# Second layer's combine chain: sum kept in the gather buffer, and the pipeline-fill steps moved from Pool to the Vector engine

A Trainium2 kernel in raw Bass, reviewed for correctness before it was run.

## The reference

~~~python
import numpy as np
import jax
import jax.numpy as jnp
def _softmax(x, axis=-1):
    return jax.nn.softmax(x, axis=axis)
def _gelu(x):
    return jax.nn.gelu(x, approximate=True)
def _silu(x):
    return jax.nn.silu(x)
def _sigmoid(x):
    return jax.nn.sigmoid(x)
def _layernorm(x, axis=-1, eps=1e-05):
    m = jnp.mean(x, axis=axis, keepdims=True)
    v = jnp.var(x, axis=axis, keepdims=True)
    return (x - m) / jnp.sqrt(v + eps)
def _scatter_add(tgt, idx, src, axis=0):
    return tgt.at[idx].add(src)
def _segment_sum(src, seg, n):
    return jax.ops.segment_sum(src, seg, n)
kernel_name = 'mk_hybrid_d1_jaxref_r8_485be2'
def setup_inputs(seed: int=0):
    np.random.seed(seed)
    _w = jnp.asarray
    def _L0_attn_a_setup():
        import jax, jax.numpy as jnp
        import numpy as np
        import math
        N_HEADS = 8
        def _head_dirs():
            t = np.array([[(i >> 2 & 1) * 2 - 1, (i >> 1 & 1) * 2 - 1, (i & 1) * 2 - 1] for i in range(8)], dtype=np.float32)
            return jnp.asarray(t / np.sqrt(3.0, dtype=np.float32))
        key = jax.random.key(seed)
        k1, k2, k3, k4 = jax.random.split(key, 4)
        B, T, C = (2, 256, 128)
        x = jax.random.normal(k1, (B, T, C), dtype=jnp.float32)
        w_qkv = jax.random.normal(k2, (C, 3 * C), dtype=jnp.float32) * (1.0 / math.sqrt(C))
        w_out = jax.random.normal(k3, (C, C), dtype=jnp.float32) * (1.0 / math.sqrt(C))
        head_scales = jax.random.normal(k4, (N_HEADS,), dtype=jnp.float32) * 0.1
        return {'x': x, 'w_qkv': w_qkv, 'w_out': w_out, 'head_scales': head_scales}
    _L0_attn_a_in = _L0_attn_a_setup()
    def _L0_attn_b_setup():
        import jax, jax.numpy as jnp
        import numpy as np
        NUM_HEADS = 16
        key = jax.random.key(seed)
        kx, kq, kk, kv = jax.random.split(key, 4)
        N, S, D = (2, 512, 128)
        scale = 1.0 / np.sqrt(D)
        x = jax.random.normal(kx, (N, S, D), dtype=jnp.float32)
        Wq = jax.random.normal(kq, (D, D), dtype=jnp.float32) * scale
        Wk = jax.random.normal(kk, (D, D), dtype=jnp.float32) * scale
        Wv = jax.random.normal(kv, (D, D), dtype=jnp.float32) * scale
        return {'x': x, 'Wq': Wq, 'Wk': Wk, 'Wv': Wv}
    _L0_attn_b_in = _L0_attn_b_setup()
    def _L0_ffn_setup():
        import jax, jax.numpy as jnp
        import numpy as np
        B, S, D, F, E = (2, 256, 128, 512, 8)
        LN_EPS = 1e-05
        def _layer_norm(x, gamma, beta):
            mu = jnp.mean(x, axis=-1, keepdims=True)
            var = jnp.mean(jnp.square(x - mu), axis=-1, keepdims=True)
            return (x - mu) * jax.lax.rsqrt(var + LN_EPS) * gamma + beta
        key = jax.random.key(seed)
        ks = jax.random.split(key, 8)
        def xavier(k, shape):
            fan_in, fan_out = (shape[-1], shape[-2])
            a = jnp.sqrt(6.0 / (fan_in + fan_out))
            return jax.random.uniform(k, shape, jnp.float32, -a, a)
        return {'tgt': jax.random.normal(ks[0], (B, S, D), jnp.float32), 'Wr': xavier(ks[1], (E, D)), 'br': jnp.zeros((E,), jnp.float32), 'W1': xavier(ks[2], (E, F, D)), 'b1': jnp.zeros((E, F), jnp.float32), 'W2': xavier(ks[3], (E, D, F)), 'b2': jnp.zeros((E, D), jnp.float32), 'gamma': jnp.ones((D,), jnp.float32), 'beta': jnp.zeros((D,), jnp.float32)}
    _L0_ffn_in = _L0_ffn_setup()
    _d = {'L0_attn_a_x': _L0_attn_a_in['x'], 'L0_attn_a_w_qkv': _L0_attn_a_in['w_qkv'], 'L0_attn_a_w_out': _L0_attn_a_in['w_out'], 'L0_attn_a_head_scales': _L0_attn_a_in['head_scales'], 'L0_attn_b_Wq': _L0_attn_b_in['Wq'], 'L0_attn_b_Wk': _L0_attn_b_in['Wk'], 'L0_attn_b_Wv': _L0_attn_b_in['Wv'], 'L0_ffn_Wr': _L0_ffn_in['Wr'], 'L0_ffn_br': _L0_ffn_in['br'], 'L0_ffn_W1': _L0_ffn_in['W1'], 'L0_ffn_b1': _L0_ffn_in['b1'], 'L0_ffn_W2': _L0_ffn_in['W2'], 'L0_ffn_b2': _L0_ffn_in['b2'], 'L0_ffn_gamma': _L0_ffn_in['gamma'], 'L0_ffn_beta': _L0_ffn_in['beta']}
    _x0 = _d['L0_attn_a_x']
    _d['L0_attn_a_x'] = jax.random.normal(jax.random.fold_in(jax.random.key(seed), 1), (16, 256, 128), dtype=_x0.dtype)
    del _x0
    return _d
def reference(L0_attn_a_x, L0_attn_a_w_qkv, L0_attn_a_w_out, L0_attn_a_head_scales, L0_attn_b_Wq, L0_attn_b_Wk, L0_attn_b_Wv, L0_ffn_Wr, L0_ffn_br, L0_ffn_W1, L0_ffn_b1, L0_ffn_W2, L0_ffn_b2, L0_ffn_gamma, L0_ffn_beta):
    def _L0_attn_a_ref(x, w_qkv, w_out, head_scales):
        import jax, jax.numpy as jnp
        import numpy as np
        import math
        N_HEADS = 8
        def _head_dirs():
            t = np.array([[(i >> 2 & 1) * 2 - 1, (i >> 1 & 1) * 2 - 1, (i & 1) * 2 - 1] for i in range(8)], dtype=np.float32)
            return jnp.asarray(t / np.sqrt(3.0, dtype=np.float32))
        B, T, C = x.shape
        H = N_HEADS
        hd = C // H
        scale = 1.0 / math.sqrt(hd)
        dirs = _head_dirs()
        qkv = (x @ w_qkv).reshape(B, T, 3, H, hd)
        q = jnp.transpose(qkv[:, :, 0], (0, 2, 1, 3))
        k = jnp.transpose(qkv[:, :, 1], (0, 2, 1, 3))
        v = jnp.transpose(qkv[:, :, 2], (0, 2, 1, 3))
        scores = jnp.einsum('bhqd,bhkd->bhqk', q, k) * scale
        causal = jnp.tril(jnp.ones((T, T), dtype=bool))
        scores = jnp.where(causal[None, None], scores, -jnp.inf)
        q_proj = jnp.einsum('bhtd,hd->bht', q[..., :3], dirs)
        k_proj = jnp.einsum('bhtd,hd->bht', k[..., :3], dirs)
        geo = q_proj[..., :, None] * k_proj[..., None, :]
        scores = scores + head_scales[None, :, None, None] * geo
        attn = jax.nn.softmax(scores, axis=-1)
        out = jnp.einsum('bhqk,bhkd->bqhd', attn, v).reshape(B, T, C)
        return out @ w_out
    def _L0_attn_b_ref(x, Wq, Wk, Wv):
        import jax, jax.numpy as jnp
        import numpy as np
        NUM_HEADS = 16
        N, S, D = x.shape
        H = NUM_HEADS
        hd = D // H
        q = (x @ Wq.T).reshape(N, S, H, hd).transpose(0, 2, 1, 3)
        k = (x @ Wk.T).reshape(N, S, H, hd).transpose(0, 2, 1, 3)
        v = (x @ Wv.T).reshape(N, S, H, hd).transpose(0, 2, 1, 3)
        energy = jnp.einsum('nhqd,nhkd->nhqk', q, k)
        attn = jax.nn.softmax(energy / jnp.sqrt(jnp.float32(hd)), axis=3)
        out = jnp.einsum('nhql,nhld->nhqd', attn, v)
        return out.transpose(0, 2, 1, 3).reshape(N, S, D)
    def _L0_ffn_ref(tgt, Wr, br, W1, b1, W2, b2, gamma, beta):
        import jax, jax.numpy as jnp
        import numpy as np
        B, S, D, F, E = (2, 256, 128, 512, 8)
        LN_EPS = 1e-05
        def _layer_norm(x, gamma, beta):
            mu = jnp.mean(x, axis=-1, keepdims=True)
            var = jnp.mean(jnp.square(x - mu), axis=-1, keepdims=True)
            return (x - mu) * jax.lax.rsqrt(var + LN_EPS) * gamma + beta
        logits = jnp.einsum('bsd,ed->bse', tgt, Wr) + br
        top_v, top_i = jax.lax.top_k(logits, 2)
        top_w = jax.nn.softmax(top_v, axis=-1)
        n_exp = logits.shape[-1]
        router_w = jnp.sum(jax.nn.one_hot(top_i, n_exp, dtype=top_w.dtype) * top_w[..., None], axis=-2)
        h = jnp.einsum('bsd,efd->bsef', tgt, W1) + b1
        h = jax.nn.relu(h)
        o = jnp.einsum('bsef,edf->bsed', h, W2) + b2
        tgt2 = jnp.einsum('bsed,bse->bsd', o, router_w)
        return _layer_norm(tgt + tgt2, gamma, beta)
    x = L0_attn_a_x
    x = x + _L0_attn_a_ref(_layernorm(x, axis=-1), L0_attn_a_w_qkv, L0_attn_a_w_out, L0_attn_a_head_scales)
    x = x + _L0_ffn_ref(_layernorm(x, axis=-1), L0_ffn_Wr, L0_ffn_br, L0_ffn_W1, L0_ffn_b1, L0_ffn_W2, L0_ffn_b2, L0_ffn_gamma, L0_ffn_beta)
    x = x + _L0_attn_b_ref(_layernorm(x, axis=-1), L0_attn_b_Wq, L0_attn_b_Wk, L0_attn_b_Wv)
    x = x + _L0_ffn_ref(_layernorm(x, axis=-1), L0_ffn_Wr, L0_ffn_br, L0_ffn_W1, L0_ffn_b1, L0_ffn_W2, L0_ffn_b2, L0_ffn_gamma, L0_ffn_beta)
    return x
_drawn_inputs = setup_inputs
def setup_inputs(seed=0):
    import zlib
    import numpy as np
    out = dict(_drawn_inputs(seed))
    spreads = {'L0_ffn_br': (0.0, 0.1),
     'L0_ffn_b1': (0.0, 0.1),
     'L0_ffn_b2': (0.0, 0.1),
     'L0_ffn_gamma': (1.0, 0.2),
     'L0_ffn_beta': (0.0, 0.1)}
    factors = {}
    for name, (base, spread) in spreads.items():
        noise = np.random.default_rng([zlib.crc32(name.encode()), seed]).standard_normal(out[name].shape)
        drawn = base * np.exp(spread * noise) if base else spread * noise
        out[name] = jnp.asarray(drawn.astype(out[name].dtype))
    for name, factor in factors.items():
        out[name] = (out[name] * factor).astype(out[name].dtype)
    return out
~~~

## The kernel before

This version passed the check below.

Parts that the change does not touch are left out, as marked.

~~~python
from contextlib import ExitStack
import numpy as np
import concourse.bass as bass
from concourse import mybir
F32 = mybir.dt.float32
BF16 = mybir.dt.bfloat16
I32 = mybir.dt.int32
U32 = mybir.dt.uint32
ACT = mybir.ActivationFunctionType
ALU = mybir.AluOpType
AX = mybir.AxisListType
P = 128
B = 16
T = 256
QC = T // P
NT = B * QC
F = 512
FC = F // P
E = 8
TILE = 256
NJ = (2 * B * T + E * (TILE - 1)) // TILE
SLOTS = 3
WCOLS = F + FC * P + FC + 1
EPS = 1e-5
MASKED = -1.0e30
PIPE = 8
RING = 3
REGION = B * T + TILE
SPARE = NJ - 2 * B * T // TILE
ROW = P + 2
PAIRS = 2 * B * T
COMBINE, NORM, PROJECT, STACK, MAXIMA, EXPS, LAST = range(7)
OUTPUT, ROUTE, SEND = (7, 6), (8, 7), 8
STAGES = 9
FIRST = 3
STAGES_OF = (PIPE, PIPE + 1)
assert NJ % SLOTS == 0
BANK = [dict(mxT=0, oT=1, lnT=0, tT=0, qk=1, lg=0, v=0, onT=0, pr=0, rank=0),
        dict(mxT=0, lnT=0, v=0, qk=1, tT=0, lg=0, oT=0, oT2=1, rank=1)]
LAYERS = [
# ... lines 41 to 62 left out
class Waiting:
    def __init__(self, engine, semaphore):
        self.engine, self.semaphore = engine, semaphore
    def wait_ge(self, name, n, apart=False):
        if isinstance(n, At):
            assert n.c >= 1, (name, n.a, n.c)
            n = val(n)
            if apart:
                n = self.engine.to_reg(n)
                self.engine.wait_ge(self.semaphore("consts_made"), 1)
            self.engine.wait_ge(self.semaphore(name), n)
        elif n > 0:
            self.engine.wait_ge(self.semaphore(name), n)
# ... lines 76 to 86 left out
def build(nc, x_in, w_a, w_o, wq_t, w_b, hs_in, wr, br, wall, gamma, beta, consts, counts, id_in, pads, out):
    with ExitStack() as ctx:
        def sb(name, shape, dt=F32):
            return ctx.enter_context(nc.sbuf_tensor(name, shape, dt))
        def pb(name):
            return ctx.enter_context(nc.psum_tensor(name, [P, 512], F32))
        scr = [nc.dram_tensor(f"scr{i}", (2, 3, P, T), BF16).ap() for i in range(RING)]
        xs = nc.dram_tensor("xs", (E * REGION + SPARE * TILE, ROW), F32).ap()
        ys = nc.dram_tensor("ys", (PAIRS + (E + SPARE) * TILE, P), F32).ap()
# ... lines 96 to 169 left out
        yt = sb("yt", [P, SLOTS, QC, P])
        yg = sb("yg", [P, RING, 2, QC, P])
        r = sb("r", [P, RING, QC, P])
        pS = [pb("score0"), pb("score1")]
# ... lines 174 to 179 left out
        def s_(name):
            if name not in sems:
                sems[name] = ctx.enter_context(nc.semaphore(name))
            return sems[name]
        for name in """consts_in x_in proj_in weights_in bf_made consts_made filled wq_ps wq_made ones_set spare_in
            c_sum c_add c_stats1 c_stats c_eps c_rstd c_bias c_norm c_gam c_bet c_x
            n_stats1 n_stats n_eps n_rstd n_bias ln_ready lnT_ps lnT_sb qk_ps part1 less1 part2 less2 part3 v_ps v_sb
            max_ps max_read mxT_ps m_hi m_lo exp_ps exp_done av_done o_sb oT_ps rden_done on_done onT_ps onT_sb
            pr_ps x_ready t_stats1 t_stats t_eps t_rstd t_bias t_ready tT_ps tT_sb lg_ps lg_done mx8_done ix8_done
            ixf_done diff e_done oh_done ohb_done den_done w0_done w1_done rank_ps place_done rank_read pick_done
            placed_done index_done id_done chain tiles_known pads_in xT_ps xT_sb idw_done h_ps h_act h_dve y_ps
# ... lines 191 to 195 left out
        block = ctx.enter_context(nc.Block())
        def steps(eng, stages, step):
            for s in range(stages):
                step(s, s, [k for k in range(stages) if 0 <= s - k < B])
            with eng.engine.Fori(0, (B - stages) // RING) as i:
                for u in range(RING):
                    step(At(i, RING, stages + u), stages + u, list(range(stages)))
            for s in range(after_loop(stages), B + stages - 1):
                step(s, s, [k for k in range(stages) if 0 <= s - k < B])
        def after_loop(stages):
            return B - (B - stages) % RING
        def attention_steps(eng, li, step):
            early = 1 - li
            steps(eng, STAGES_OF[li], lambda s, m, on_: step(s + early, m + early, [k + early for k in on_]))
        def nth(b, slot, li):
            return (b - slot) // RING + 1 + li * len(range(slot, B, RING))
        def sent(b, slot, li):
            return nth(b, slot, li) * 64
        def tok(b):
            return ds(b * QC, QC)
        def tile_of(a, b, c):
            return a[:, ds(b * QC + c, 1), :].rearrange("p a d -> p (a d)")
        CN, LN, TN = 0, 1, 2
        def dve_stats(src, which, slot):
            for c in range(QC):
                ins = nc.vector.bn_stats(stats[:, which, c, :], src(c))
            return ins
        def dve_mean_var(which, slot):
            for c in range(QC):
                ins = nc.vector.bn_aggr(mv[:, which, slot, c, :], stats[:, which, c, :])
            return ins
        def dve_eps(dve, which, pre, v, slot):
            dve.wait_ge(pre + "_stats", v)
            nc.vector.tensor_scalar(rstd[:, which, slot, :, 0], mv[:, which, slot, :, 1], EPS, None, ALU.add)\
                .then_inc(s_(pre + "_eps"), 1)
        def pool_rstd(pool, which, pre, v, slot):
            pool.wait_ge(pre + "_eps", v)
            half = halfm[:, which, :] if isinstance(which, slice) else halfm[:, 0, :]
            nc.gpsimd.tensor_tensor(rstd[:, which, slot, :, 1], rstd[:, which, slot, :, 0], half, ALU.pow)\
                .then_inc(s_(pre + "_rstd"), 1)
        def dve_bias(dve, which, pre, v, slot):
            dve.wait_ge(pre + "_rstd", v)
            nc.vector.scalar_tensor_tensor(out=rstd[:, which, slot, :, 0], in0=mv[:, which, slot, :, 0], scalar=-1.0,
                                           in1=rstd[:, which, slot, :, 1], op0=ALU.mult, op1=ALU.mult)\
                .then_inc(s_(pre + "_bias"), 1)
        def act_normalise(act, src, dst, which, pre, v, slot):
            act.wait_ge(pre + "_bias", v)
            for c in range(QC):
                ins = nc.scalar.activation(dst(c), src(c), ACT.Identity, bias=rstd[:, which, slot, c, 0:1],
                                           scale=rstd[:, which, slot, c, 1:2])
            return ins
        def sp_results(sp, b, slot, li):
            sp.wait_ge("c_sum", B * li + b + 1 - RING, apart=True)
            for k in range(2):
                src = ys[ds(b * T + k * B * T, T), :].rearrange("(c p) d -> p c d", p=P)
                nc.sync.dma_start(yg[:, slot, k, :, :], src).then_inc(s_(f"y_in{slot}"), 16)
        def pool_sum(pool, b, slot, li):
            v = B * li + b + 1
            pool.wait_ge(f"y_in{slot}", nth(b, slot, li) * 32)
            pool.wait_ge("c_x", v - RING)
            nc.gpsimd.tensor_tensor(r[:, slot, :, :], yg[:, slot, 0, :, :], yg[:, slot, 1, :, :], ALU.add)\
                .then_inc(s_("c_sum"), 1)
        def add_input(eng, ops, b, slot, li):
            v = B * li + b + 1
            eng.wait_ge("c_sum", v)
            ops.tensor_tensor(r[:, slot, :, :], r[:, slot, :, :], t[:, tok(b), :], ALU.add)\
                .then_inc(s_("c_add"), 1)
        def scale(eng, ops, b, slot, li):
            eng.wait_ge("c_norm", B * li + b + 1)
            ops.tensor_tensor(r[:, slot, :, :], r[:, slot, :, :], gam[:, :, :], ALU.mult)\
                .then_inc(s_("c_gam"), 1)
        def shift_and_add(eng, ops, b, slot, li):
            v = B * li + b + 1
            eng.wait_ge("c_gam", v)
            ops.tensor_tensor(r[:, slot, :, :], r[:, slot, :, :], bet[:, :, :], ALU.add).then_inc(s_("c_bet"), 1)
            eng.wait_ge("c_bet", v)
            ops.tensor_tensor(x[:, tok(b), :], x[:, tok(b), :], r[:, slot, :, :], ALU.add).then_inc(s_("c_x"), 1)
        def counts_of(li):
            L0 = LAYERS[0]
            return B * L0["groups"] * L0["banks"] * li, B * L0["groups"] * li, 2 * B * li
        def names(li, s, m):
            b = [s - k for k in range(STAGES)]
            return b, [(m - k) % RING for k in range(STAGES)], [n + (B * li + 1) for n in b]
        def both_norms(li, b, V, on_):
            which = ([CN] if COMBINE in on_ and li else []) + ([LN] if NORM in on_ else [])
            return which and slice(which[0], which[-1] + 1), V[0] if li else V[1]
        def misc(li, name, n, rows=P, at=0):
            return pX[BANK[li][name]][0:rows, at:at + n]
        def act_attention(act, li):
            L = LAYERS[li]
            H, hd, G, NB = L["H"], L["hd"], L["groups"], L["banks"]
            e0, g0, o0 = counts_of(li)
            OUT, RTE = OUTPUT[li], ROUTE[li]
            def step(s, m, on_):
                b, sl, V = names(li, s, m)
                def exp(st, g, k):
                    if st not in on_:
                        return
                    if k == 0:
                        act.wait_ge("av_done", g0 + b[st] * G + g - 1)
                    act.wait_ge("exp_ps", e0 + (b[st] * G + g) * NB + k + 1)
                    nc.scalar.activation(prob[:, g % 2, k, :], pS[(g * NB + k) % 2][:, :], ACT.Exp)\
                        .then_inc(s_("exp_done"), 1)
                def results(st, half):
                    if st not in on_:
                        return
                    n = G // 2
                    act.wait_ge("av_done", g0 + b[st] * G + (half + 1) * n)
                    nc.scalar.copy(oT[:, sl[st], half * n:half * n + n, :],
                                   pO[half][:, 0:n * T].rearrange("p (a t) -> p a t", a=n)).then_inc(s_("o_sb"), 1)
                def part(i):
                    if PROJECT not in on_:
                        return
                    act.wait_ge(("qk_ps", "less1", "less2")[i], V[2])
# ... lines 310 to 314 left out
                def values():
                    if MAXIMA in on_:
                        act.wait_ge("v_ps", V[4])
                        nc.scalar.copy(vaug[:, sl[4], :, 0:H, 0:hd],
# ... lines 319 to 397 left out
        def stack_source(slot, li, a, first, n, by, copies):
            L = LAYERS[li]
# ... lines 400 to 403 left out
        def sp_attention(sp, li):
            L = LAYERS[li]
            H, hd, G, NB = L["H"], L["hd"], L["groups"], L["banks"]
            e0, g0, _ = counts_of(li)
            OUT, RTE = OUTPUT[li], ROUTE[li]
            def step(s, m, on_):
# ... lines 410 to 412 left out
                if EXPS in on_:
                    for i, made in enumerate(("m_hi", "m_lo")):
                        sp.wait_ge(made, V[EXPS], apart=True)
                        nc.sync.dma_start(qst[L["rows"] + i:L["rows"] + i + 1, sl[EXPS], 0:H, :],
                                     mparts[0:2 * H, sl[EXPS], i, :]).then_inc(s_(f"m_in{sl[EXPS]}"), 16)
                if STACK in on_:
                    i3 = sl[3]
                    sp.wait_ge(f"scr_w{i3}", 16 * nth(b[3], i3, li), apart=True)
                    sp.wait_ge("exp_ps", e0 + (b[3] - RING + 1) * G * NB, apart=True)
                    if isinstance(s, int) and s < STACK + RING:
                        sp.wait_ge("ones_set", 1 + li)
                    at = [0, 0]
                    for a, first, n, by, copies in L["stack"]:
# ... lines 426 to 430 left out
                if RTE in on_:
                    sp.wait_ge("t_ready", V[RTE], apart=True)
                    nc.sync.dma_start(t[:, tok(b[RTE]), :], row[:, sl[RTE], :, 0, 0:P])\
                        .then_inc(s_(f"t_cp{sl[RTE]}"), 16)
                    nc.sync.dma_start(row[:, sl[RTE], :, 1, 0:P], row[:, sl[RTE], :, 0, 0:P])\
                        .then_inc(s_(f"t_cp{sl[RTE]}"), 16)
                if PROJECT in on_:
                    i2 = sl[2]
                    sp.wait_ge("part3", V[2], apart=True)
                    if not isinstance(s, int) or b[2] >= RING:
                        sp.wait_ge(f"st_in{i2}", stacked(b[2] - RING, i2, li), apart=True)
                    nc.sync.dma_start(scr[i2].rearrange("a s p t -> p (a s) t"),
                                 parts[:, i2, :, :, :].rearrange("p a s t -> p (a s) t"))\
                        .then_inc(s_(f"scr_w{i2}"), 16)
            attention_steps(sp, li, step)
        def pe_attention(pe, li):
            L = LAYERS[li]
            H, hd, G, NB, R = L["H"], L["hd"], L["groups"], L["banks"], L["rows"]
            e0, g0, o0 = counts_of(li)
            OUT, RTE = OUTPUT[li], ROUTE[li]
# ... lines 451 to 697 left out
        def dve_attention(dve, li):
            L = LAYERS[li]
            H, hd, G, NB = L["H"], L["hd"], L["groups"], L["banks"]
            e0, _, _ = counts_of(li)
            OUT, RTE = OUTPUT[li], ROUTE[li]
            TNS = (OUT, RTE)[li]
            def step(s, m, on_):
# ... lines 705 to 715 left out
                def norms(i):
# ... lines 717 to 720 left out
                    if i == -1 and NORM in on_:
                        if li:
                            dve.wait_ge("c_x", V[1] - B, apart=True)
                        else:
                            first = isinstance(s, int) and b[1] < FIRST
                            dve.wait_ge("x_in", 16 if first else 32, apart=True)
                        ins = dve_stats(lambda c: tile_of(x, b[1], c), LN, slot)
                        if not (COMBINE in on_ and li):
                            ins.then_inc(s_("n_stats1"), 1)
                    elif i == -1:
                        return
                    elif i == 0:
                        if COMBINE in on_ and li:
                            dve.wait_ge("c_add", b[0] + 1, apart=True)
                            dve_stats(lambda c: r[:, sl[0], c, :], CN, slot).then_inc(s_("n_stats1"), 1)
                    elif i == 1:
                        dve.wait_ge("n_stats1", v, apart=True)
                        for w in range(which.start, which.stop):
                            ins = dve_mean_var(w, slot)
                        ins.then_inc(s_("n_stats"), 1)
                    elif i == 2:
                        dve_eps(dve, which, "n", v, slot)
# ... lines 743 to 758 left out
                def choose(i):
# ... lines 760 to 762 left out
                    if i == 0:
# ... lines 764 to 766 left out
                        nc.vector.tensor_tensor(lg[:, slot, :, :],
                                                misc(li, "lg", QC * E).rearrange("p (c e) -> p c e", c=QC),
                                                brs[:, :, :], ALU.add).then_inc(s_("lg_done"), 1)
                    elif i == 1:
                        dve.wait_ge("lg_done", v, apart=True)
                        for c in range(QC):
                            ins = nc.vector.max(mx8[:, slot, c, :], lg[:, slot, c, :])
                        ins.then_inc(s_("mx8_done"), 1)
                    elif i == 2:
                        dve.wait_ge("mx8_done", v, apart=True)
                        for c in range(QC):
                            ins = nc.vector.max_index(ix8[:, slot, c, :], mx8[:, slot, c, :], lg[:, slot, c, :])
                        ins.then_inc(s_("ix8_done"), 1)
                        nc.vector.tensor_tensor(dv[:, slot, 0, :], mx8[:, slot, :, 1], mx8[:, slot, :, 0],
                                                ALU.subtract).then_inc(s_("diff"), 1)
                    elif i == 3:
                        dve.wait_ge("ix8_done", v)
# ... lines 784 to 793 left out
                def send_to(i):
# ... lines 795 to 797 left out
                    if i == 0:
# ... lines 799 to 802 left out
                        nc.vector.tensor_tensor(place[:, :, :],
                                                misc(li, "rank", QC * E).rearrange("p (c e) -> p c e", c=QC),
                                                run[:, :].unsqueeze(1).to_broadcast([P, QC, E]), ALU.add)\
                            .then_inc(s_("place_done"), 1)
                        dve.wait_ge("den_done", v)
                        nc.vector.reciprocal(row[:, slot, :, 0, P + 1], dv[:, slot, 2, :]).then_inc(s_("w0_done"), 1)
                        dve.wait_ge("place_done", v)
                        nc.vector.tensor_tensor(run[:, :], misc(li, "rank", E, at=QC * E), run[:, :], ALU.add)\
                            .then_inc(s_("rank_read"), 1)
                        nc.vector.tensor_tensor(pick[:, :, :, :], oh[:, :, :, :],
                                                place[:, :, :].unsqueeze(2).to_broadcast([P, QC, 2, E]), ALU.mult)\
                            .then_inc(s_("pick_done"), 1)
                        dve.wait_ge("w0_done", v)
                        nc.vector.tensor_tensor(row[:, slot, :, 1, P + 1], row[:, slot, :, 0, P + 1],
                                                dv[:, slot, 1, :], ALU.mult).then_inc(s_("w1_done"), 1)
                        dve.wait_ge("pick_done", v)
                        nc.vector.tensor_reduce(placed[:, :, :], pick[:, :, :, :], axis=AX.X, op=ALU.add)\
                            .then_inc(s_("placed_done"), 1)
                    else:
                        dve.wait_ge("placed_done", v)
                        nc.vector.tensor_copy(index[:, slot, :, :], placed[:, :, :]).then_inc(s_("index_done"), 1)
                def shift(i):
                    if EXPS not in on_:
                        return
                    src = misc(li, "mxT", P, rows=2 * H)
                    if i == 0:
                        dve.wait_ge("mxT_ps", V[EXPS])
                        dve.wait_ge(f"m_in{sl[EXPS]}", nth(b[EXPS], sl[EXPS], li) * 32 - 32)
                        nc.vector.tensor_scalar(mparts[0:2 * H, sl[EXPS], 0, :], src, -1.0, None, ALU.mult)\
                            .then_inc(s_("m_hi"), 1)
                    else:
                        dve.wait_ge("m_hi", V[EXPS])
                        nc.vector.scalar_tensor_tensor(out=mparts[0:2 * H, sl[EXPS], 1, :], in0=src, scalar=-1.0,
                                                       in1=mparts[0:2 * H, sl[EXPS], 0, :], op0=ALU.mult,
                                                       op1=ALU.subtract).then_inc(s_("m_lo"), 1)
                def x_ready():
                    if TNS not in on_:
                        return
                    if li:
                        dve.wait_ge("on_done", B + (b[TNS] + 1) * 2)
                        more = on[:, sl[TNS], :, :]
                    else:
                        dve.wait_ge("pr_ps", V[OUT])
                        more = misc(li, "pr", T).rearrange("p (c d) -> p c d", c=QC)
                    nc.vector.tensor_tensor(x[:, tok(b[TNS]), :], x[:, tok(b[TNS]), :], more, ALU.add)\
                        .then_inc(s_("x_ready"), 1)
                def t_stats(i):
                    if TNS in on_ and i < 3:
                        v, slot = V[TNS], sl[TNS]
                        if i == 0:
                            dve.wait_ge("x_ready", v, apart=True)
                            dve_stats(lambda c: tile_of(x, b[TNS], c), TN, slot).then_inc(s_("t_stats1"), 1)
                        elif i == 1:
                            dve.wait_ge("t_stats1", v, apart=True)
                            dve_mean_var(TN, slot).then_inc(s_("t_stats"), 1)
                        else:
                            dve_eps(dve, TN, "t", v, slot)
                    if RTE in on_ and i == 3:
                        dve_bias(dve, TN, "t", V[RTE], sl[RTE])
                if li == 0:
                    maxima(0, 0)
                    shift(0)
                    t_stats(3)
                    shift(1)
                    norms(-1)
                    maxima(0, 1)
                    norms(1)
                    normed(0)
                    norms(2)
                    maxima(0, 2)
                    maxima(1, 0)
                    choose(0)
                    norms(3)
                    maxima(1, 1)
                    choose(1)
                    choose(2)
                    choose(3)
                    maxima(1, 2)
                    choose(4)
                    choose(5)
                    x_ready()
                    t_stats(0)
                    t_stats(1)
                    send_to(0)
                    t_stats(2)
                    send_to(1)
                else:
                    maxima(0, 0)
                    shift(0)
                    x_ready()
                    shift(1)
                    maxima(0, 1)
                    t_stats(0)
                    maxima(0, 2)
                    t_stats(1)
                    maxima(0, 3)
                    t_stats(2)
                    maxima(1, 0)
                    norms(-1)
                    maxima(1, 1)
                    t_stats(3)
                    maxima(1, 2)
                    maxima(1, 3)
                    maxima(2, 0)
                    norms(0)
                    choose(0)
                    maxima(2, 1)
                    choose(1)
                    norms(1)
                    maxima(2, 2)
                    choose(2)
                    normed(0)
                    maxima(2, 3)
                    choose(3)
                    norms(2)
                    maxima(3, 0)
                    choose(4)
                    maxima(3, 1)
                    choose(5)
                    norms(3)
                    maxima(3, 2)
                    normed(1)
                    maxima(3, 3)
                    send_to(0)
                    send_to(1)
            attention_steps(dve, li, step)
        def pool_attention(pool, li):
            OUT, RTE = OUTPUT[li], ROUTE[li]
            def step(s, m, on_):
                b, sl, V = names(li, s, m)
                def send():
                    if SEND not in on_:
                        return
                    slot = sl[SEND]
                    if li == 0 and isinstance(s, int):
                        pool.wait_ge("weights_in", 16 * 6)
                    pool.wait_ge("index_done", V[SEND])
                    if not isinstance(s, int) or b[SEND]:
                        pool.wait_ge(f"scat{(slot - 1) % RING}", sent(b[SEND] - 1, (slot - 1) % RING, li))
                    pool.wait_ge(f"t_cp{slot}", nth(b[SEND], slot, li) * 32)
                    nc.gpsimd.tensor_copy(row[:, slot, :, :, P].bitcast(I32), ids[:, tok(b[SEND]), :])\
                        .then_inc(s_("id_done"), 1)
                    pool.wait_ge("id_done", V[SEND], apart=True)
                    for c in range(QC):
                        for k in range(2):
                            nc.gpsimd.indirect_dma_start(
                                out=xs, out_offset=bass.IndirectOffsetOnAxis(ap=index[:, slot, c, k:k + 1], axis=0),
                                in_=row[:, slot, c, k, :], in_offset=None).then_inc(s_(f"scat{slot}"), 16)
                which, v = both_norms(li, b, V, on_)
                slot = sl[0]
                if COMBINE in on_ and li:
                    pool_sum(pool, b[0], slot, 0)
                    add_input(pool, nc.gpsimd, b[0], slot, 0)
                if li:
                    if RTE in on_:
                        pool_rstd(pool, TN, "t", V[RTE], sl[RTE])
                    send()
                if which:
                    pool_rstd(pool, which, "n", v, slot)
                if COMBINE in on_ and li:
                    pool.wait_ge("n_rstd", v, apart=True)
                    for c in range(QC):
                        ins = nc.gpsimd.tensor_scalar(r[:, slot, c, :], r[:, slot, c, :], mv[:, CN, slot, c, 0:1],
                                                      rstd[:, CN, slot, c, 1:2], ALU.subtract, ALU.mult)
                    ins.then_inc(s_("c_norm"), 1)
                    scale(pool, nc.gpsimd, b[0], slot, 0)
                    shift_and_add(pool, nc.gpsimd, b[0], slot, 0)
                if not li:
                    if OUT in on_:
                        pool_rstd(pool, TN, "t", V[OUT], sl[OUT])
                    send()
            attention_steps(pool, li, step)
        chained = [0]
        def link(dve, ins):
            chained[0] += 1
            ins.then_inc(s_("chain"), 1)
            dve.wait_ge("chain", chained[0])
        def dve_tiles(dve, li):
            dve.wait_ge("rank_read", B * (li + 1))
            if li:
                for k in range(SLOTS):
                    dve.wait_ge(f"w_in{k}", 16 * (NJ // SLOTS))
            nc.vector.tensor_copy(pad_row[:, :], run[:, :])
            link(dve, nc.vector.tensor_tensor(ct[:, :], run[:, :], first_row, ALU.subtract))
            link(dve, nc.vector.tensor_scalar(ct_i[:, :], ct[:, :], float(TILE - 1), None, ALU.add))
            link(dve, nc.vector.tensor_scalar(ct_s[:, :], ct_i[:, :], TILE.bit_length() - 1, None,
                                              ALU.logical_shift_right))
            link(dve, nc.vector.tensor_copy(tiles[:, :], ct_s[:, :]))
            nc.vector.tensor_scalar(skip[:, :], tiles[:, :], -float(TILE), float(REGION), ALU.mult, ALU.add)
            u, d, k = tiles, 1, 0
            while d < E:
                dst = upto[k % 2]
                nc.vector.tensor_copy(dst[:, 0:d], u[:, 0:d])
                link(dve, nc.vector.tensor_tensor(dst[:, d:E], u[:, d:E], u[:, 0:E - d], ALU.add))
                u, d, k = dst, 2 * d, k + 1
            link(dve, nc.vector.tensor_tensor(past[:, :, :], iotaj.unsqueeze(2).to_broadcast([P, NJ, E]),
                                              u[:, :].unsqueeze(1).to_broadcast([P, NJ, E]), ALU.is_ge))
            nc.vector.tensor_reduce(t_exp[:, :], past[:, :, :], axis=AX.X, op=ALU.add)
            link(dve, nc.vector.tensor_tensor(skipped[:, :, :], past[:, :, :],
                                              skip[:, :].unsqueeze(1).to_broadcast([P, NJ, E]), ALU.mult))
            link(dve, nc.vector.tensor_reduce(t_row[:, :], skipped[:, :, :], axis=AX.X, op=ALU.add))
            nc.vector.tensor_scalar(t_exp_i[:, :], t_exp[:, :], float(E - 1), None, ALU.min)
            nc.vector.scalar_tensor_tensor(out=t_row_i[:, :], in0=iotaj, scalar=float(TILE), in1=t_row[:, :],
                                           op0=ALU.mult, op1=ALU.add).then_inc(s_("tiles_known"), 1)
            link(dve, nc.vector.tensor_copy(run[:, :], first_row))
        def tile_loop(eng, body):
            first = SLOTS + 1
            turns = (NJ - first - 1) // SLOTS
            for j in range(first):
                body(j, j % SLOTS)
            with eng.engine.Fori(0, turns) as i:
                for k in range(first, first + SLOTS):
                    body(At(i, SLOTS, k), k % SLOTS)
# ... lines 1016 to 1019 left out
        def before(j, n):
            return isinstance(j, int) and j < n
        def pad(ops, experts):
            for e in experts:
                at = ops.value_load(pad_row[0:1, e:e + 1], min_val=0, max_val=E * REGION - TILE)
                ops.dma_start(xs[bass.ds(at, TILE), :], pads[e * TILE:(e + 1) * TILE, :])\
                    .then_inc(s_("pads_in"), 16)
        def sp_experts(sp, li):
            sp.wait_ge("tiles_known", li + 1)
            pad(nc.sync, range(E // 2, E))
            sp.wait_ge("pads_in", 16 * E * (li + 1))
            sp.wait_ge("spare_in", 16)
            for k in range(RING):
                sp.wait_ge(f"scat{k}", sent(B - 1 - (B - 1 - k) % RING, k, li))
            def body(j, k):
                n = nc.sync.snap(val(j)) if isinstance(j, At) else j
                sp.wait_ge("yT_sb", NJ * li + j + 1 - SLOTS, apart=True)
                e = nc.sync.value_load(t_exp_i[0:1, bass.ds(n, 1)], min_val=0, max_val=E - 1)
                at = nc.sync.value_load(t_row_i[0:1, bass.ds(n, 1)], min_val=0,
                                   max_val=E * REGION + (SPARE - 1) * TILE)
                nc.sync.dma_start(wsl[:, k, :], wall[bass.ds(e, 1), :, :].rearrange("a p c -> p (a c)"))\
                    .then_inc(s_(f"w_in{k}"), 16)
                sp.wait_ge("idw_done", NJ * li + j + 1 - SLOTS, apart=True)
                sp.wait_ge("xT_ps", NJ * li + j + 1 - SLOTS, apart=True)
                nc.sync.dma_start(xt[:, k, :, :], xs[bass.ds(at, TILE), :].rearrange("(c p) d -> p c d", p=P))\
                    .then_inc(s_(f"xt_in{k}"), 16)
            tile_loop(sp, body)
        def pe_experts(pe, li):
            n0 = NJ * li
# ... lines 1049 to 1099 left out
        def dve_experts(dve, li):
# ... lines 1101 to 1104 left out
            def weighed(j, k):
# ... lines 1106 to 1110 left out
                for c in range(QC):
                    ins = nc.vector.tensor_scalar(yt[:, k, c, :], pYT[:, c * P:(c + 1) * P], idw[:, k, c, 1:2],
                                                  None, ALU.mult)
                ins.then_inc(s_("yt_sb"), 1)
            def body(j, k):
                for f in (1, 3):
# ... lines 1117 to 1127 left out
        def pool_experts(pool, li):
# ... lines 1129 to 1131 left out
            def body(j, k):
                pool.wait_ge("yt_sb", NJ * li + j + 1, apart=True)
                for c in range(QC):
                    nc.gpsimd.indirect_dma_start(
# ... lines 1136 to 1138 left out
        def pool_fill(pool, L):
# ... lines 1140 to 1143 left out
            pool.wait_ge("filled", n + 1)
            nc.gpsimd.memset(vaug[:, :, :, :, :], 0.0).then_inc(s_("filled"), 1)
            pool.wait_ge("filled", n + 2)
            nc.gpsimd.memset(vaug[:, :, :, :, L["hd"]:L["hd"] + 1], 1.0).then_inc(s_("ones_set"), 1)
        @block.sync
        def _(sp):
            sp = Waiting(sp, s_)
            nc.sync.dma_start(cst[:, :, :], consts.rearrange("s p c -> p s c")).then_inc(s_("consts_in"), 16)
# ... lines 1152 to 1170 left out
            for li in range(2):
                sp_attention(sp, li)
                sp_experts(sp, li)
                for k in range(SLOTS):
                    sp.wait_ge(f"y_out{k}", 32 * (NJ // SLOTS) * (li + 1))
            def step(s, m, on_):
                if 0 in on_:
                    sp_results(sp, s, m % RING, 1)
            steps(sp, 3, step)
            sp.wait_ge("out_w", 16 * B)
        @block.vector
        def _(dve):
# ... lines 1183 to 1200 left out
            for a in range(4):
                nc.vector.tensor_copy(maskm_n[:, a, :], cst[:, 1, :])
                ins = nc.vector.tensor_copy(maske_n[:, a, :], cst[:, 2, :])
            ins.then_inc(s_("consts_made"), 1)
            dve.wait_ge("proj_in", 16 * 2)
            dve.wait_ge("wq_ps", 1)
            nc.vector.tensor_copy(wqkv[0][:, 0, :], pX[0][:, 0:P])
            nc.vector.tensor_scalar(wqkv[1][:, 0, :], wqkv[1][:, 0, :], float(LAYERS[1]["hd"]) ** -0.5, None,
                                    ALU.mult).then_inc(s_("wq_made"), 1)
            for li in range(2):
                dve_attention(dve, li)
                dve_tiles(dve, li)
                dve_experts(dve, li)
            def step(s, m, on_):
                if 0 in on_:
                    slot, v = m % RING, s + 1
                    add_input(dve, nc.vector, s, slot, 1)
                    dve.wait_ge("c_add", v + B, apart=True)
                    dve_stats(lambda c: r[:, slot, c, :], CN, slot).then_inc(s_("c_stats1"), 1)
                if 1 in on_:
                    dve_bias(dve, CN, "c", s, (m - 1) % RING)
                if 0 in on_:
                    dve.wait_ge("c_stats1", v, apart=True)
                    dve_mean_var(CN, slot).then_inc(s_("c_stats"), 1)
                    dve_eps(dve, CN, "c", v, slot)
                if 2 in on_:
# ... lines 1227 to 1243 left out
        def _(act):
# ... lines 1245 to 1251 left out
            def step(s, m, on_):
                if 1 in on_:
                    slot = (m - 1) % RING
                    act_normalise(act, lambda c: r[:, slot, c, :], lambda c: r[:, slot, c, :], CN, "c",
                                  s, slot).then_inc(s_("c_norm"), 1)
                if 2 in on_:
                    b = s - 2
                    act.wait_ge("c_x", b + B + 1, apart=True)
                    nc.scalar.dma_start(out[ds(b, 1), :, :].rearrange("a (c p) d -> p (a c) d", p=P),
                                        x[:, tok(b), :]).then_inc(s_("out_w"), 16)
            steps(act, 3, step)
        @block.gpsimd
# ... lines 1264 to 1278 left out
def kernel(**inputs):
# ... lines 1280 to 1284 left out
    D = P
    def by_row(w, H):
        return w.reshape(D, H, D // H).transpose(0, 2, 1).reshape(D, D)
    HA, HB = LAYERS[0]["H"], LAYERS[1]["H"]
# ... lines 1289 to 1313 left out
    arrays = {
# ... lines 1315 to 1320 left out
        "hs_in": _np.tile(a["L0_attn_a_head_scales"], D // HA).reshape(D, 1),
# ... lines 1322 to 1330 left out
    for name, array in arrays.items():
        array = _np.ascontiguousarray(array)
        given["in_" + name] = array
        aps[name] = nc.dram_tensor("in_" + name, array.shape, _mybir.dt.from_np(array.dtype),
                                   kind="ExternalInput").ap()
    out = nc.dram_tensor("out_x", (B, T, D), F32, kind="ExternalOutput").ap()
# ... lines 1337 to 1340 left out
~~~

## The change

The change shortens the start of the second layer. In the first steps, where COMBINE runs and MAXIMA does not yet, the otherwise idle Vector engine adds the residual, normalises, scales, shifts and updates `x`; later steps keep this work on Pool. `pool_sum` now sums in place in `yg`, so it no longer waits for `r` to be free; that wait moves into `add_input`, and the reload of `yg` waits on `c_add`. In the first layer `t_stats(2)` moves ahead of `send_to(0)`, so Pool gets its variance sooner.

~~~diff
--- before.py
+++ after.py
@@ -244,23 +244,30 @@
                 ins = nc.scalar.activation(dst(c), src(c), ACT.Identity, bias=rstd[:, which, slot, c, 0:1],
                                            scale=rstd[:, which, slot, c, 1:2])
             return ins
         def sp_results(sp, b, slot, li):
-            sp.wait_ge("c_sum", B * li + b + 1 - RING, apart=True)
+            sp.wait_ge("c_add", B * li + b + 1 - RING, apart=True)
             for k in range(2):
                 src = ys[ds(b * T + k * B * T, T), :].rearrange("(c p) d -> p c d", p=P)
                 nc.sync.dma_start(yg[:, slot, k, :, :], src).then_inc(s_(f"y_in{slot}"), 16)
         def pool_sum(pool, b, slot, li):
-            v = B * li + b + 1
             pool.wait_ge(f"y_in{slot}", nth(b, slot, li) * 32)
-            pool.wait_ge("c_x", v - RING)
-            nc.gpsimd.tensor_tensor(r[:, slot, :, :], yg[:, slot, 0, :, :], yg[:, slot, 1, :, :], ALU.add)\
+            nc.gpsimd.tensor_tensor(yg[:, slot, 0, :, :], yg[:, slot, 0, :, :], yg[:, slot, 1, :, :], ALU.add)\
                 .then_inc(s_("c_sum"), 1)
         def add_input(eng, ops, b, slot, li):
             v = B * li + b + 1
             eng.wait_ge("c_sum", v)
-            ops.tensor_tensor(r[:, slot, :, :], r[:, slot, :, :], t[:, tok(b), :], ALU.add)\
+            eng.wait_ge("c_x", v - RING)
+            ops.tensor_tensor(r[:, slot, :, :], yg[:, slot, 0, :, :], t[:, tok(b), :], ALU.add)\
                 .then_inc(s_("c_add"), 1)
+        def normalise(eng, ops, b, slot):
+            eng.wait_ge("n_rstd", b + 1, apart=True)
+            for c in range(QC):
+                ins = ops.tensor_scalar(r[:, slot, c, :], r[:, slot, c, :], mv[:, CN, slot, c, 0:1],
+                                        rstd[:, CN, slot, c, 1:2], ALU.subtract, ALU.mult)
+            ins.then_inc(s_("c_norm"), 1)
+        def early(li, s, on_):
+            return li and COMBINE in on_ and MAXIMA not in on_
         def scale(eng, ops, b, slot, li):
             eng.wait_ge("c_norm", B * li + b + 1)
             ops.tensor_tensor(r[:, slot, :, :], r[:, slot, :, :], gam[:, :, :], ALU.mult)\
                 .then_inc(s_("c_gam"), 1)
@@ -882,10 +889,10 @@
                     choose(5)
                     x_ready()
                     t_stats(0)
                     t_stats(1)
+                    t_stats(2)
                     send_to(0)
-                    t_stats(2)
                     send_to(1)
                 else:
                     maxima(0, 0)
                     shift(0)
@@ -902,8 +909,10 @@
                     maxima(1, 1)
                     t_stats(3)
                     maxima(1, 2)
                     maxima(1, 3)
+                    if early(li, s, on_):
+                        add_input(dve, nc.vector, b[0], sl[0], 0)
                     maxima(2, 0)
                     norms(0)
                     choose(0)
                     maxima(2, 1)
@@ -919,8 +928,12 @@
                     choose(4)
                     maxima(3, 1)
                     choose(5)
                     norms(3)
+                    if early(li, s, on_):
+                        normalise(dve, nc.vector, b[0], sl[0])
+                        scale(dve, nc.vector, b[0], sl[0], 0)
+                        shift_and_add(dve, nc.vector, b[0], sl[0], 0)
                     maxima(3, 2)
                     normed(1)
                     maxima(3, 3)
                     send_to(0)
@@ -951,21 +964,18 @@
                 which, v = both_norms(li, b, V, on_)
                 slot = sl[0]
                 if COMBINE in on_ and li:
                     pool_sum(pool, b[0], slot, 0)
-                    add_input(pool, nc.gpsimd, b[0], slot, 0)
+                    if not early(li, s, on_):
+                        add_input(pool, nc.gpsimd, b[0], slot, 0)
                 if li:
                     if RTE in on_:
                         pool_rstd(pool, TN, "t", V[RTE], sl[RTE])
                     send()
                 if which:
                     pool_rstd(pool, which, "n", v, slot)
-                if COMBINE in on_ and li:
-                    pool.wait_ge("n_rstd", v, apart=True)
-                    for c in range(QC):
-                        ins = nc.gpsimd.tensor_scalar(r[:, slot, c, :], r[:, slot, c, :], mv[:, CN, slot, c, 0:1],
-                                                      rstd[:, CN, slot, c, 1:2], ALU.subtract, ALU.mult)
-                    ins.then_inc(s_("c_norm"), 1)
+                if COMBINE in on_ and li and not early(li, s, on_):
+                    normalise(pool, nc.gpsimd, b[0], slot)
                     scale(pool, nc.gpsimd, b[0], slot, 0)
                     shift_and_add(pool, nc.gpsimd, b[0], slot, 0)
                 if not li:
                     if OUT in on_:
~~~

## The check

The check is the build for the chip, then a run in the instruction-level simulator with its race detector on. The run must end, and the outputs must be finite and agree with the reference within bounds. The ways it can end:

A. it passes
B. a data race: two accesses to the same memory (SBUF, PSUM or DRAM) that nothing orders, a PSUM bank conflict among them
C. a semaphore race: a wait that different increments can meet, or an increment or clear that is not ordered with a wait and can change what the wait sees
D. deadlock or hang: instructions wait on each other for ever, whether the build finds the cycle, the simulator stops, or the run times out
E. NaN or inf turns up in an output or on the way
F. wrong values: finite, but they differ from the reference by more than the check allows
G. a read of memory that was never written or still holds another tile's data, or an access out of bounds
H. the build refuses the kernel: no space, an operand or instruction that the hardware rules do not allow, or a check of the builder such as low-precision accumulation
I. the chip stops the program with an error

## The review, before the run

**Which steps move.** For `li == 1` there are nine stages, and `early` holds for s = 0..3. The Vector engine therefore combines batches 0..3 and Pool combines 4..15. The loop covers steps 9..14 with every stage on, so no trip mixes the two paths.

**`yg`.** SP writes it, Pool sums it in place after `y_in`, and `add_input` reads it after `c_sum`. The reload waits for `c_add` at `B * li + b + 1 - RING`, the last reader three batches earlier. For the final pass, b = 0 waits only for 14, but SP has already waited on the second layer's `y_out`. Safe.

**`r`.** `add_input` overwrites the slot after `c_x >= v - RING`. At b = 4 that is `c_x >= 2`, so batch 1, the previous user of slot 1, is finished. `bn_stats` reads `r` before the normalise through `n_stats1`, `n_stats` and `n_eps`. Safe.

**Semaphores now raised by two engines.** `c_add`, `c_norm`, `c_gam`, `c_bet` and `c_x` pass from Vector to Pool at b = 4.
- Pool's step 3 `pool_rstd` waits for `n_eps` of that step. Vector raises it only after `c_add >= 4`, so Pool's fifth `c_add` cannot overtake.
- Pool's step 4 `pool_rstd` follows Vector's `norms(-1)`, which waits for `c_x >= 4`. Later increments of the other four are therefore ordered too.

**`t`, `x`, `gam`, `bet` read on Vector.** Pool waited for `t_cp` and `weights_in` in the first layer, and `c_sum` carries that to Vector. Safe.

**Deadlock.** In step 0 the order is `c_sum`, `c_add`, `n_stats1`, `n_eps`, `n_rstd`, `c_norm`, `c_x`. No engine waits for something later in its own stream. Moving `t_stats(2)` only makes `t_eps` earlier.

**`n_rstd` and `rstd`: least trust.** The old code waited `pool.wait_ge("n_rstd", v, apart=True)`. Here `v` came from `both_norms`: `V[0] if li`, and `names` builds V as `n + (B * li + 1)`. In the second layer that is 17 + b. The new helper has `eng.wait_ge("n_rstd", b + 1, apart=True)`, which is 1..16.

The first layer already raised `n_rstd` sixteen times, once per NORM step, through the same `pool_rstd(pool, which, "n", v, slot)`. Nothing shown clears it. Every wait in `normalise` is therefore met before the second layer starts and orders nothing. The `c_` semaphores do start from zero for this combine, but the `n_` ones carry the first layer's 16.

On Pool, for b = 4..15, `pool_rstd` writes `rstd[:, which, slot, :, 1]`. The next compute instruction is the `tensor_scalar` that reads `rstd[:, CN, slot, c, 1:2]`. No other wait stands between them. Program order on Pool does not count as ordering here: the kernel guards Pool's other same-engine dependencies with semaphores, such as `eng.wait_ge("c_norm", ...)` in `scale`.

On Vector, for b = 0..3, the writer is another engine. The only possible rescue is `norms(3)` just before, whose body is left out. A `dve_bias` there would wait for the correct `n_rstd` count. If it is gated on NORM, step 0 has no such wait. The read would then reach CN entries of `rstd` that the first layer, using LN only, never wrote. That could surface as NaN. Even if `norms(3)` covers Vector, the Pool steps stay open.

**Shapes and numerics.** `tensor_scalar` with two fp32 `[P, 1]` pointers and subtract then multiply is legal on Vector. The additions keep their order. In the loop `b + 1` is an `At` with a positive constant, so the assertion in `wait_ge` holds. SBUF use does not grow.

A 0.07, B 0.73, C 0.02, D 0.02, E 0.06, F 0.05, G 0.03, H 0.01, I 0.01

Forecast: B

## The result

The version read memory that it had not written, or went out of bounds.

~~~text
RuntimeError: Attempt to read data for sbuf tensor rstd (id: 33) accessed memory that's uninitialized
~~~

## The repair

A later version passed the same check. Against the failing version:

~~~diff
--- before.py
+++ after.py
@@ -254,19 +254,19 @@
             nc.gpsimd.tensor_tensor(yg[:, slot, 0, :, :], yg[:, slot, 0, :, :], yg[:, slot, 1, :, :], ALU.add)\
                 .then_inc(s_("c_sum"), 1)
         def add_input(eng, ops, b, slot, li):
             v = B * li + b + 1
             eng.wait_ge("c_sum", v)
             eng.wait_ge("c_x", v - RING)
             ops.tensor_tensor(r[:, slot, :, :], yg[:, slot, 0, :, :], t[:, tok(b), :], ALU.add)\
                 .then_inc(s_("c_add"), 1)
         def normalise(eng, ops, b, slot):
-            eng.wait_ge("n_rstd", b + 1, apart=True)
+            eng.wait_ge("n_rstd", B + b + 1, apart=True)
             for c in range(QC):
                 ins = ops.tensor_scalar(r[:, slot, c, :], r[:, slot, c, :], mv[:, CN, slot, c, 0:1],
                                         rstd[:, CN, slot, c, 1:2], ALU.subtract, ALU.mult)
             ins.then_inc(s_("c_norm"), 1)
         def early(li, s, on_):
             return li and COMBINE in on_ and MAXIMA not in on_
         def scale(eng, ops, b, slot, li):
             eng.wait_ge("c_norm", B * li + b + 1)
             ops.tensor_tensor(r[:, slot, :, :], r[:, slot, :, :], gam[:, :, :], ALU.mult)\
~~~

## Why

The fault is the constant in the new helper's wait: `eng.wait_ge("n_rstd", b + 1, apart=True)`. The code it replaced waited for `v`. In the second layer `both_norms` returns `V[0]` as `v`, and `names` builds it as `n + (B * li + 1)`, so for batch b it is 17 + b. The helper dropped the first layer's 16.

**The count.** In the first layer `both_norms` selects LN only, because CN needs `COMBINE in on_ and li`. `pool_rstd(pool, which, "n", v, slot)` runs there once per NORM step, so it raises `n_rstd` sixteen times. In the second layer it runs once in each step with COMBINE or NORM on, and the result for batch b is increment 17 + b. The helper waits for 1 to 16, values already reached.

**Step 0 of the second layer.** Only stage 0 is on, so b = 0, the slot is 0 and `early` holds.
- Vector's `add_input` waits for `c_sum` at 1. Pool raises that in its second-layer stream, after all sixteen first-layer `pool_rstd` calls.
- Vector then runs `norms(0)`, `norms(1)` and `norms(2)`. The last calls `dve_eps`, which writes column 0 of `rstd` for CN and raises `n_eps`.
- Pool has to see that `n_eps` before its `pow` writes column 1.
- Vector does not hold for it at the helper. The wait for 1 is already met, and the next instruction reads `rstd[:, CN, slot, c, 1:2]`.

The first layer never wrote a CN entry of column 1, so, unless `norms(3)` holds Vector back, the bytes are still unwritten when Vector reads them. That fits the tool's message about `rstd`.

**Where the message can come from.** It names no slot, but the code narrows it to b = 0, 1 or 2 on Vector. Each is the first use of its slot. By b = 3 slot 0 holds the value of batch 0. Pool's own `normalise` starts at b = 4, when every slot has been written once, so a Pool read could be stale or unordered but not unwritten.

**The repair.** It changes one line: `eng.wait_ge("n_rstd", B + b + 1, apart=True)`. With B = 16 this is 17 + b, exactly the increment made by that step's `pool_rstd`. Vector now waits for Pool's write, and Pool waits for its own. It is a cure: the read follows the right write, nothing is prefilled, and the repaired version passed the same check. As nothing else changed, the moved work, the in-place sum in `yg` and the reordered `t_stats(2)` did not cause the failure.

**Not settled.** The body of `norms(3)` is left out, so whether it delays Vector in any of steps 0 to 2 cannot be read, nor which of the three batches failed. Whether the race detector would next have objected to Pool's unguarded write and read, had the slots been filled beforehand, was not run.

## On a chip

It can do harm on the Vector side: the Trainium skill's "Trainium Architecture — The Big Picture" says that engines run in parallel and are ordered only by semaphores, so Vector can normalise with whatever bytes `rstd` holds and put wrong values in `x`. For the Pool steps harm is not shown: the skill's "GPSIMD Engine Reference" describes stale reads where another core wrote the partitions, and here each core reads partitions that it wrote itself.

## The review in hindsight

The review named the cause: the old wait came to 17 + b, the helper waits for 1 to 16, and the first layer has already supplied those. It chose another letter, B, and gave G 0.03.

What misled was the weight put on "Even if `norms(3)` covers Vector, the Pool steps stay open." The run does not refute that sentence, but the review rested the forecast on Pool's same-engine ordering, which first matters at b = 4. The question was what fails first, and the Vector reads at b = 0 to 2 come earlier.

The review had the needed fact: it wrote that the read would reach "CN entries of `rstd` that the first layer, using LN only, never wrote". It then took this as something that "could surface as NaN". An access to memory never written is case G, and nothing was worked out for the tool refusing the read itself. Tracing step 0 would have shown the order: `dve_eps` raises `n_eps`, Pool's `pow` must still follow, and Vector's wait for 1 is already met.

The body of `norms(3)` is left out, so the doubt about it was fair.

## What to carry to other kernels

When a wait moves into a helper, recompute its threshold from the semaphore's whole history: a counter that runs across layers needs the earlier layers' increments in the constant. Semaphores side by side in one chain can have different bases, as `n_rstd` did here with 16 more than the `c_` ones. A threshold already reached by the earlier layers' increments does not order the read after this layer's write, so then ask what the reader finds on its earliest trip; if no earlier phase wrote those bytes, the first failure can be an uninitialised read rather than a reported race.
